# A change to a kernel

A Trainium2 kernel in Tile for eight cores. Each change is traced through the code before it is run; then its result is given, and at the end why.

## The inputs

From the reference program:

~~~python
kernel_name = 'mk_prb_d1_jaxref_r4_628b53'
~~~

The reference program's inputs, by name, type and shape, before any split over the cores:

~~~text
L0_attn_x: bfloat16 [4, 1024, 512]
L0_attn_Wq: bfloat16 [512, 512]
L0_attn_bq: bfloat16 [512]
L0_attn_Wk: bfloat16 [512, 512]
L0_attn_bk: bfloat16 [512]
L0_attn_Wv: bfloat16 [512, 512]
L0_attn_bv: bfloat16 [512]
L0_attn_Wo: bfloat16 [512, 512]
L0_attn_bo: bfloat16 [512]
L0_ffn_gate_w: bfloat16 [8, 512]
L0_ffn_w1: bfloat16 [8, 704, 512]
L0_ffn_w2: bfloat16 [8, 512, 352]
~~~

## The kernel

This version passes the check below.

~~~python
import contextlib
import numpy as np
import ml_dtypes
import concourse.bass as bass
from concourse import mybir
from concourse.libnrt import PhysicalAddress
from concourse.masks import make_identity
from concourse.replica_groups import get_dma_mask_from_physical, logical_to_physical_core_id
BF = mybir.dt.bfloat16
F32 = mybir.dt.float32
I32 = mybir.dt.int32
U32 = mybir.dt.uint32
I16 = mybir.dt.int16
AF = mybir.ActivationFunctionType
ALU = mybir.AluOpType
AX = mybir.AxisListType
CAP = 176
NS = 8 * CAP
SCALE = 1.0 / np.sqrt(32.0)
def input_shard_spec():
    return {
        "L0_attn_x": (("core_a", "core_b"), None, None),
        "L0_attn_Wq": ("hbm", None),
        "L0_attn_Wk": ("hbm", None),
        "L0_attn_Wv": ("hbm", None),
        "L0_attn_bq": ("hbm",),
        "L0_attn_bk": ("hbm",),
        "L0_attn_bv": ("hbm",),
    }
def _tables():
    bf = ml_dtypes.bfloat16
    pos = np.arange(1024)
    cq = np.zeros((128, 1024), np.float32)
    ck = np.zeros((128, 1024), np.float32)
    sel = np.zeros((2, 128, 9, 32), np.float32)
    cq[24] = 1.0
    ck[0] = (pos // 128) * 128
    ck[1] = pos % 128
    ck[2] = 1.0
    for j, src in enumerate([0, 1, 0, 1, 2, 2, 2, 2, 2, 2]):
        sel[:, src, 8, j] = 1.0
    for r in range(16):
        cq[25 + r] = np.where(r > pos // 64, -128.0, 0.0)
        ck[3 + r] = (pos // 64 == r) * 1.0
        sel[:, 25 + r, 0:8, 10 + r] = 1.0
        sel[:, 3 + r, 8, 10 + r] = 1.0
    for h in range(8):
        s = 2.0 ** (-0.5 * (h + 1))
        rem = -(s * pos.astype(np.float64))
        for j in range(3):
            piece = rem.astype(np.float32).astype(bf)
            cq[3 * h + j] = piece.astype(np.float32)
            rem = rem - piece.astype(np.float64)
        sh = np.float32(s).astype(bf).astype(np.float64)
        sl = np.float32(s - sh).astype(bf).astype(np.float64)
        for hf in range(2):
            f = 2.0 ** (-4 * hf)
            sel[hf, 24, h, 0:2] = sh * f
            sel[hf, 24, h, 2:4] = sl * f
            for j in range(3):
                sel[hf, 3 * h + j, h, 4 + j] = f
    return cq.astype(bf), ck.astype(bf), sel.reshape(2, 128, 288).astype(bf)
def _target(arm, r):
    rank = arm.logical % 8
    phys = logical_to_physical_core_id(arm.logical - rank + r)
    pa = PhysicalAddress.from_phys(phys)
    mask = get_dma_mask_from_physical(arm.pa.phys, phys)
    return dict(pid=pa.pnc, routing_id=pa.rid, dma_engine_mask=mask), bin(mask).count("1")
def kernel(tc, ins, outs):
    nc = tc.nc
    out = outs[0]
    x = ins["L0_attn_x"][0]
    w1 = ins["L0_ffn_w1"]
    w2 = ins["L0_ffn_w2"]
    cq_np, ck_np, sel_np = _tables()
    cq_d = nc.inline_tensor(cq_np, name="tab_cq")
    ck_d = nc.inline_tensor(ck_np, name="tab_ck")
    sel_d = nc.inline_tensor(sel_np, name="tab_sel")
    par_np = np.zeros((128, 4), np.float32)
    odd = (np.arange(128) // 32) % 2
    for ab in range(2):
        par_np[:, ab] = odd == ab
        par_np[:, 2 + ab] = np.where(odd == ab, SCALE, 1.0)
    par_d = nc.inline_tensor(par_np, name="tab_par")
    pid = nc.partition_id()
    hf = pid % 2
    fh = (pid + 1) % 2
    ET = mybir.EngineType
    with (
        tc.sbuf_pool(name="cst", bufs=1) as cst,
        tc.sbuf_pool(name="wk2", bufs=2) as wk2,
        tc.sbuf_pool(name="wk4", bufs=4) as wk4,
        tc.psum_pool(name="psS", bufs=2) as psS,
        tc.psum_pool(name="psO", bufs=1) as psO,
        tc.psum_pool(name="psM", bufs=3) as psM,
        tc.tile_pool(name="dr", bufs=1, space=bass.MemoryType.DRAM) as dr,
        contextlib.ExitStack() as ctx,
    ):
        ctx.enter_context(tc.manual_schedule())
        elym = tc.sbuf_pool(name="ely", bufs=1)
        ely = elym.__enter__()
        wsrc = cst.tile([128, 512], BF, name="wsrc")
        nc.vector.memset(wsrc[:], 0.0)
        gw = ely.tile([8, 512], BF, name="gw")
        nc.gpsimd.dma_start(out=gw[:], in_=ins["L0_ffn_gate_w"][:, :])
        xa = ely.tile([128, 8, 512], BF, name="xa")
        xv = x.rearrange("(i h p) e -> p h i e", h=2, p=128)
        nc.sync.dma_start(out=xa[:, 0:2].unsqueeze(1), in_=xv[:, bass.ds(hf, 1), 0:2])
        nc.scalar.dma_start(out=xa[:, 2:4].unsqueeze(1), in_=xv[:, bass.ds(hf, 1), 2:4])
        nc.sync.dma_start(out=xa[:, 4:6].unsqueeze(1), in_=xv[:, bass.ds(fh, 1), 0:2])
        nc.scalar.dma_start(out=xa[:, 6:8].unsqueeze(1), in_=xv[:, bass.ds(fh, 1), 2:4])
        wT = {}
        for nm in ("Wk", "Wq", "Wv"):
            wT[nm] = ely.tile([128, 4, 256], BF, name=f"{nm}T")
            nc.sync.dma_start_transpose(out=wT[nm][:], in_=ins[f"L0_attn_{nm}"][:, :])
        xe_d = dr.tile([3 * NS, 512], BF, name="xe_d")
        y_d = dr.tile([3 * NS, 512], BF, name="y_d")
        epst = cst.tile([128, 1], F32, name="epst")
        nc.vector.memset(epst[:], 1e-5)
        dmy = cst.tile([128, 1], F32, name="dmy")
        nc.scalar.activation(dmy[:], epst[:], AF.Sqrt)
        onesb = ely.tile([128, 128], BF, name="onesb")
        nc.vector.memset(onesb[:], 1.0)
        idt = cst.tile([128, 128], BF, name="idt")
        make_identity(nc, idt[:])
        bqk = ely.tile([128, 2, 2], BF, name="bqk")
        for w, nm in enumerate(("bq", "bk")):
            nc.gpsimd.dma_start(out=bqk[:, w, :], in_=ins[f"L0_attn_{nm}"].rearrange("(g p) -> p g", p=128))
        bvb = ely.tile([128, 256], BF, name="bvb")
        nc.gpsimd.dma_start(out=bvb[:], in_=ins["L0_attn_bv"].rearrange("(o d) -> o d", o=1).broadcast_to([128, 256]))
        bob = ely.tile([128, 512], BF, name="bob")
        nc.gpsimd.dma_start(out=bob[:], in_=ins["L0_attn_bo"].rearrange("(o d) -> o d", o=1).broadcast_to([128, 512]))
        ltri = ely.tile([128, 128], BF, name="ltri")
        cmask = cst.tile([128, 128], BF, name="cmask")
        nc.gpsimd.affine_select(out=ltri[:], in_=onesb[:], pattern=[[1, 128]], compare_op=ALU.is_gt, fill=0.0, base=0, channel_multiplier=-1)
        nc.gpsimd.affine_select(out=cmask[:], in_=onesb[:], pattern=[[1, 128]], compare_op=ALU.is_ge, fill=0.0, base=0, channel_multiplier=-1)
        iota8 = cst.tile([128, 8], F32, name="iota8")
        nc.gpsimd.iota(iota8[:], pattern=[[1, 8]], base=0, channel_multiplier=0, allow_small_or_imprecise_dtypes=True)
        V = cst.tile([128, 8, 8, 64], BF, name="V")
        nc.gpsimd.memset(V[:, :, :, 32:64], 0.0)
        nc.gpsimd.memset(V[:, :, :, 32:33], 1.0)
        ck = ely.tile([128, 1024], BF, name="ck")
        cq = ely.tile([128, 1024], BF, name="cq")
        nc.vector.memset(ck[:], 0.0)
        nc.vector.memset(cq[:], 0.0)
        par = cst.tile([128, 4], F32, name="par")
        nc.scalar.dma_start(out=par[:], in_=par_d[:, :])
        sel = ely.tile([128, 288], BF, name="sel")
        nc.scalar.dma_start(out=sel[:].unsqueeze(1), in_=sel_d.rearrange("h p c -> p h c")[:, bass.ds(hf, 1)])
        nc.scalar.dma_start(out=ck[0:32, :], in_=ck_d[0:32, :])
        nc.scalar.dma_start(out=cq[0:48, :], in_=cq_d[0:48, :])
        nc.sync.dma_start(out=xe_d[0:NS, :].rearrange("(p r) e -> p r e", p=128), in_=wsrc[:].unsqueeze(1).to_broadcast([128, 11, 512]))
        def warm(n):
            wp = psS.tile([128, 2, 512], F32, name="wm", tag="S")
            for _ in range(n):
                nc.tensor.matmul(wp[:, 0, :], lhsT=wsrc[:, 0:128], rhs=wsrc[:], start=True, stop=True)
        w1T = [None] * 8
        w2T = [None] * 8
        xeT = [None] * 8
        def load_expert(e):
            a = cst.tile([128, 4, 704], BF, name=f"w1T{e}")
            nc.sync.dma_start_transpose(out=a[:], in_=w1[e])
            b = cst.tile([128, 3, 512], BF, name=f"w2T{e}")
            if e < 7:
                v = w2.rearrange("e h i -> (e h i)")
                v = bass.AP(v.tensor, e * 512 * 352, [[352, 512], [1, 384]])
                nc.sync.dma_start_transpose(out=b[:], in_=v)
            else:
                nc.sync.dma_start_transpose(out=b[:, 0:2, :], in_=w2[e][:, 0:256])
                nc.sync.dma_start_transpose(out=b[:, 2:3, :], in_=w2[e][:, 224:352])
                nc.gpsimd.memset(b[0:32, 2, :], 0.0)
            w1T[e], w2T[e] = a, b
        def load_xe(e):
            a = cst.tile([128, 4, CAP], BF, name=f"xeT{e}")
            nc.sync.dma_start_transpose(out=a[:], in_=xe_d[CAP * e : CAP * e + CAP, :])
            xeT[e] = a
        for e in range(3):
            load_expert(e)
        warm(7)
        gps = psM.tile([128, 4, 8], BF, name="gps", tag="M")
        for k in range(4):
            nc.tensor.transpose(gps[:, k, :], gw[:, 128 * k : 128 * k + 128], idt[0:8, 0:8])
        st = ely.tile([128, 8, 6], F32, name="st")
        mv = ely.tile([128, 8, 2], F32, name="mv")
        rstd = cst.tile([128, 8], F32, name="rstd")
        xn = cst.tile([128, 8, 512], BF, name="xn")
        xoT = ely.tile([128, 4, 512], BF, name="xoT")
        def stats(*ts):
            for t in ts:
                nc.vector.bn_stats(st[:, t, :], xa[:, t, :])
            for t in ts:
                nc.vector.bn_aggr(mv[:, t, :], st[:, t, :])
        def norm_dve(*ts):
            for t in ts:
                nc.vector.tensor_scalar(out=xn[:, t, :], in0=xa[:, t, :], scalar1=mv[:, t, 0:1], scalar2=rstd[:, t : t + 1], op0=ALU.subtract, op1=ALU.mult)
        xnT = [cst.tile([128, 4, 2, 2, 128], BF, name=f"xnT{c}") for c in range(2)]
        def xn_transpose(t, copy):
            i = t % 4
            tp = psM.tile([128, 4, 128], BF, name="tp", tag="M")
            for k in range(4):
                nc.tensor.transpose(tp[:, k, :], xn[:, t, 128 * k : 128 * k + 128], idt[:])
            copy(xnT[i // 2][:, :, i % 2, bass.ds(hf if t < 4 else fh, 1), :], tp[:].unsqueeze(2))
        def xo_transpose(t):
            tp = psM.tile([128, 4, 128], BF, name="tp", tag="M")
            for k in range(4):
                nc.tensor.transpose(tp[:, k, :], xa[:, t, 128 * k : 128 * k + 128], idt[:])
            nc.scalar.copy(xoT[:, :, 128 * t : 128 * t + 128], tp[:])
        xo_transpose(0)
        xo_transpose(1)
        stats(0, 1)
        g0 = ely.tile([128, 4, 8], BF, name="g0")
        nc.vector.tensor_copy(g0[:], gps[:])
        gsp = psM.tile([128, 8], F32, name="gsp", tag="M")
        for k in range(4):
            nc.tensor.matmul(gsp[:], lhsT=onesb[:], rhs=g0[:, k, :], start=k == 0, stop=k == 3)
        gmean = ely.tile([128, 8], F32, name="gmean")
        nc.vector.tensor_scalar(out=gmean[:], in0=gsp[:], scalar1=1.0 / 512, scalar2=None, op0=ALU.mult)
        gcf = ely.tile([128, 4, 8], F32, name="gcf")
        nc.vector.tensor_tensor(gcf[:], g0[:], gmean[:].unsqueeze(1).to_broadcast([128, 4, 8]), op=ALU.subtract)
        gT = ely.tile([128, 4, 16], BF, name="gT")
        nc.vector.tensor_copy(gT[:, :, 0:8], gcf[:])
        nc.vector.tensor_tensor(gT[:, :, 8:16], gcf[:], gT[:, :, 0:8], op=ALU.subtract)
        xo_transpose(2)
        xo_transpose(3)
        stats(2, 3)
        nc.scalar.activation(rstd[:, 0:4], mv[:, 0:4, 1], AF.Sqrt, bias=epst[:], scale=1.0)
        lps = psM.tile([128, 4, 16], F32, name="lps", tag="M")
        for t in range(4):
            for k in range(4):
                nc.tensor.matmul(lps[:, t, :], lhsT=xoT[:, k, 128 * t : 128 * t + 128], rhs=gT[:, k, :], start=k == 0, stop=k == 3)
        warm(4)
        stats(4)
        nc.vector.reciprocal(rstd[:, 0:4], rstd[:, 0:4])
        norm_dve(0, 1, 2, 3)
        for t in range(4):
            xn_transpose(t, nc.scalar.copy)
        warm(6)
        stats(5, 6, 7)
        nc.scalar.activation(rstd[:, 4:8], mv[:, 4:8, 1], AF.Sqrt, bias=epst[:], scale=1.0)
        nc.scalar.activation(dmy[:], dmy[:], AF.Exp)
        nc.vector.reciprocal(rstd[:, 4:8], rstd[:, 4:8])
        norm_dve(4, 5, 6, 7)
        xn_transpose(4, nc.vector.tensor_copy)
        xn_transpose(5, nc.vector.tensor_copy)
        xn_transpose(6, nc.scalar.copy)
        xn_transpose(7, nc.scalar.copy)
        lg2 = ely.tile([128, 4, 16], F32, name="lg2")
        nc.vector.tensor_copy(lg2[:], lps[:])
        lg = ely.tile([128, 4, 8], F32, name="lg")
        nc.vector.tensor_tensor(lg[:], lg2[:, :, 0:8], lg2[:, :, 8:16], op=ALU.add)
        mx = cst.tile([128, 4, 8], F32, name="mx")
        mi = ely.tile([128, 4, 8], U32, name="mi")
        for t in range(4):
            nc.vector.max(mx[:, t, :], lg[:, t, :])
        for t in range(4):
            nc.vector.max_index(mi[:, t, :], mx[:, t, :], lg[:, t, :])
        ef = ely.tile([128, 4, 2], F32, name="ef")
        nc.vector.tensor_copy(ef[:], mi[:, :, 0:2])
        msk = ely.tile([128, 2, 4, 8], F32, name="msk")
        for j in range(2):
            nc.vector.tensor_tensor(msk[:, j], iota8[:].unsqueeze(1).to_broadcast([128, 4, 8]), ef[:, :, j : j + 1].to_broadcast([128, 4, 8]), op=ALU.is_equal)
        mb = ely.tile([128, 4, 8], BF, name="mb")
        nc.vector.tensor_tensor(mb[:], msk[:, 0], msk[:, 1], op=ALU.add)
        bqkf = ely.tile([128, 2, 2, 2], F32, name="bqkf")
        for w in range(2):
            for ab in range(2):
                pc = 2 + ab if w == 0 else ab
                nc.gpsimd.tensor_scalar(out=bqkf[:, w, ab, :], in0=bqk[:, w, :], scalar1=par[:, pc : pc + 1], scalar2=par[:, ab : ab + 1], op0=ALU.mult, op1=ALU.mult)
        QT = [cst.tile([128, 2, 1024], BF, name=f"QT{g}") for g in range(2)]
        KT = [cst.tile([128, 2, 1024], BF, name=f"KT{g}") for g in range(2)]
        def proj_mm(nm, g, half, wide=False):
            ctab = ck if nm == "Wk" else cq
            cs = slice(512 * half, 512 * half + 512)
            xh = xnT[half][:].rearrange("p k i h c -> p k (i h c)")
            if wide:
                pw = psS.tile([128, 2, 512], F32, name="pqw", tag="S")
                ps = [pw[:, 0, :], pw[:, 1, :]]
            else:
                ps = [psM.tile([128, 512], F32, name="pqk", tag="M")[:] for _ in range(2)]
            for k in range(4):
                for j in range(4):
                    nc.tensor.matmul(ps[j % 2][32 * j : 32 * j + 32, :], lhsT=wT[nm][:, k, 128 * g + 32 * j : 128 * g + 32 * j + 32], rhs=xh[:, k, :], start=k == 0, stop=k == 3, tile_position=(0, 32 * j))
            for j in range(4):
                ar = 32 * (j ^ 1)
                hsel = 4 * g + j if nm == "Wq" else 8
                nc.tensor.matmul(ps[j % 2][ar : ar + 32, :], lhsT=sel[:, 32 * hsel : 32 * hsel + 32], rhs=ctab[:, cs], start=True, stop=True, tile_position=(0, ar))
            return ps
        def proj_evict(ps, nm, g, half):
            cs = slice(512 * half, 512 * half + 512)
            for ab in range(2):
                if nm == "Wq":
                    nc.scalar.activation(QT[g][:, ab, cs], ps[ab], AF.Identity, bias=bqkf[:, 0, ab, g : g + 1], scale=par[:, 2 + ab : 3 + ab])
                else:
                    nc.vector.tensor_scalar(out=KT[g][:, ab, cs], in0=ps[ab], scalar1=bqkf[:, 1, ab, g : g + 1], scalar2=None, op0=ALU.add)
        def proj_chunk(nm, g, half):
            proj_evict(proj_mm(nm, g, half), nm, g, half)
        def v_chunk(t):
            ps = psM.tile([128, 256], F32, name="pv", tag="M")
            xh = xnT[t // 4][:].rearrange("p k i h c -> p k (i h c)")
            for k in range(4):
                nc.tensor.matmul(ps[:], lhsT=xh[:, k, 128 * (t % 4) : 128 * (t % 4) + 128], rhs=wT["Wv"][:, k, :], start=k == 0, stop=k == 3)
            nc.vector.tensor_tensor(V[:, t, :, 0:32], ps[:].rearrange("p (h d) -> p h d", h=8), bvb[:].rearrange("p (h d) -> p h d", h=8), op=ALU.add)
        pk = proj_mm("Wk", 0, 0, wide=True)
        pps = psM.tile([128, 4, 8], F32, name="pps", tag="M")
        for t in range(4):
            for s in range(t):
                nc.tensor.matmul(pps[:, t, :], lhsT=onesb[:], rhs=mb[:, s, :], start=s == 0, stop=False)
            nc.tensor.matmul(pps[:, t, :], lhsT=ltri[:], rhs=mb[:, t, :], start=t == 0, stop=True)
        pq = proj_mm("Wq", 0, 1, wide=True)
        pos = ely.tile([128, 2, 4, 8], F32, name="pos")
        for j in range(2):
            nc.vector.tensor_tensor(pos[:, j], msk[:, j], pps[:], op=ALU.mult)
        pj = ely.tile([128, 2, 4], F32, name="pj")
        nc.vector.reduce_sum(pj[:], pos[:], axis=AX.X)
        ov = ely.tile([128, 2, 4], F32, name="ov")
        row = ely.tile([128, 2, 4], F32, name="row")
        rowi = cst.tile([128, 2, 4], I32, name="rowi")
        nc.vector.scalar_tensor_tensor(out=row[:], in0=ef[:].rearrange("p t j -> p j t"), scalar=float(CAP), in1=pj[:], op0=ALU.mult, op1=ALU.add)
        for c in (CAP, 2 * CAP):
            nc.vector.tensor_scalar(out=ov[:], in0=pj[:], scalar1=float(c), scalar2=float(NS - CAP), op0=ALU.is_ge, op1=ALU.mult)
            nc.vector.tensor_tensor(row[:], row[:], ov[:], op=ALU.add)
        nc.vector.tensor_copy(rowi[:], row[:])
        proj_evict(pk, "Wk", 0, 0)
        scat = []
        for t in range(4):
            for j in range(2):
                si = nc.gpsimd.indirect_dma_start(out=xe_d[:], out_offset=bass.IndirectOffsetOnAxis(ap=rowi[:, j, t : t + 1], axis=0), in_=xn[:, t, :], in_offset=None)
                for p_ in scat:
                    tc.declare_no_dep(si.ins, p_.ins, reason="slot rows are distinct")
                scat.append(si)
        wts = cst.tile([128, 2, 4], F32, name="wts")
        ee = cst.tile([128, 4], F32, name="ee")
        nc.vector.tensor_tensor(ee[:], mx[:, :, 1], mx[:, :, 0], op=ALU.subtract)
        nc.vector.tensor_tensor(ee[:], ee[:], rstd[:, 0:4], op=ALU.mult)
        nc.scalar.activation(ee[:], ee[:], AF.Exp)
        proj_evict(pq, "Wq", 0, 1)
        xb = cst.tile([128, 4, 512], F32, name="xb")
        nc.gpsimd.tensor_tensor(xb[:], xa[:, 0:4], bob[:].unsqueeze(1).to_broadcast([128, 4, 512]), op=ALU.add)
        O2 = cst.tile([128, 8, 256], BF, name="O2")
        WoT = cst.tile([128, 4, 512], BF, name="WoT")
        hbuf = {}
        def expert_chunk(e, c):
            if c == 0:
                hbuf[e] = wk2.tile([128, 3, CAP], BF, name="h")
            h = hbuf[e]
            w3 = 96 if e < 7 else 128
            if c < 3:
                c0 = (0, 128, 352 - w3)[c]
                n = (128, 128, w3)[c]
                gu = psM.tile([128, 2, CAP], F32, name="gu", tag="M")
                for v in range(2):
                    for k in range(4):
                        nc.tensor.matmul(gu[0:n, v, :], lhsT=w1T[e][:, k, 352 * v + c0 : 352 * v + c0 + n], rhs=xeT[e][:, k, :], start=k == 0, stop=k == 3)
                th = wk4.tile([128, CAP], BF, name="th")
                nc.scalar.activation(th[0:n], gu[0:n, 0, :], AF.Tanh, scale=0.5)
                def rest():
                    ga = wk4.tile([128, CAP], BF, name="ga")
                    nc.vector.scalar_tensor_tensor(out=ga[0:n], in0=th[0:n], scalar=1.0, in1=gu[0:n, 0, :], op0=ALU.add, op1=ALU.mult)
                    nc.vector.tensor_tensor(h[0:n, c, :], ga[0:n], gu[0:n, 1, :], op=ALU.mult)
                rest()
                return
            for q in range(2):
                yp = psM.tile([88, 512], F32, name="yp", tag="M")
                for m in range(3):
                    n = 128 if m < 2 else w3
                    nc.tensor.matmul(yp[:], lhsT=h[0:n, m, 88 * q : 88 * q + 88], rhs=w2T[e][0:n, m, :], start=m == 0, stop=m == 2)
                ys = wk4.tile([88, 512], BF, name="ys", tag="row")
                if q == 0:
                    nc.vector.tensor_copy(ys[:], yp[:])
                else:
                    nc.scalar.copy(ys[:], yp[:])
                nc.sync.dma_start(out=y_d[CAP * e + 88 * q : CAP * e + 88 * q + 88, :], in_=ys[:])
        BLK = [(512, 512), (256, 256), (0, 256)]
        units = []
        for qb, (b0, bn) in enumerate(BLK):
            for hp in range(4):
                if qb == 0:
                    us = [[(kt, 0, 0)] for kt in range(5)] + [[(5, 128, 0), (7, 384, 384)], [(6, 256, 0)]]
                elif qb == 1:
                    us = [[(0, 0, 0), (1, 0, 256)], [(2, 0, 0), (3, 128, 256)]]
                else:
                    us = [[(0, 0, 0), (1, 128, 256)]]
                for n, u in enumerate(us):
                    units.append((qb, hp, n == 0, n == len(us) - 1, u))
        pts, ops_, obs = {}, {}, {}
        def emit_s(un):
            qb, hp, first, last, pieces = units[un]
            g, ab = hp // 2, hp % 2
            sp = psS.tile([128, 2, 512], F32, name="sp", tag="S")
            w = 0
            b0, bn = BLK[qb]
            for kt, q0, col in pieces:
                nq = bn - q0
                w = col + nq
                for j in range(2):
                    rows = slice(64 * j, 64 * j + 64)
                    nc.tensor.matmul(sp[:, j, col : col + nq], lhsT=KT[g][rows, ab, 128 * kt : 128 * kt + 128], rhs=QT[g][rows, ab, b0 + q0 : b0 + bn], start=True, stop=True)
            pt = wk4.tile([128, 2, 512], BF, name="pt")
            nc.scalar.activation(pt[:, :, 0:w], sp[:, :, 0:w], AF.Exp)
            pts[un] = pt
        def emit_mask(un):
            qb, hp, first, last, pieces = units[un]
            pt = pts[un]
            for kt, q0, col in pieces:
                if 128 * kt >= BLK[qb][0]:
                    nc.vector.tensor_tensor(pt[:, :, col : col + 128], pt[:, :, col : col + 128], cmask[:].unsqueeze(1).to_broadcast([128, 2, 128]), op=ALU.mult)
        def emit_pv(un):
            qb, hp, first, last, pieces = units[un]
            g, ab = hp // 2, hp % 2
            pt = pts.pop(un)
            if first:
                ops_[qb, hp] = psO.tile([128, 512], F32, name="op", tag="O")
            op = ops_[qb, hp]
            bn = BLK[qb][1]
            for pn, (kt, q0, col) in enumerate(pieces):
                for j in range(2):
                    hl = 4 * g + 2 * j + ab
                    nc.tensor.matmul(op[64 * j : 64 * j + 64, q0:bn], lhsT=V[:, kt, hl, :], rhs=pt[:, j, col : col + bn - q0], start=first and pn == 0, stop=last, tile_position=(0, 64 * j), skip_group_check=True)
            if last:
                ob = wk4.tile([128, 512], BF, name="ob")
                nc.vector.tensor_copy(ob[:, 0:bn], op[:, 0:bn])
                obs[qb, hp] = ob
        def finish(qb, hp):
            g, ab = hp // 2, hp % 2
            ob = obs.pop((qb, hp))
            nt = BLK[qb][1] // 128
            tp = psM.tile([128, 4, 2, 64], BF, name="tpo", tag="M")
            for n in range(nt):
                o = 128 * (2 * (n % 2) + n // 2 if nt == 4 else n)
                nc.tensor.transpose(tp[:, n].rearrange("p j d -> p (j d)"), ob[:, o : o + 128], idt[:])
            rc = wk4.tile([128, 4, 2, 1], F32, name="rc")
            nc.vector.reciprocal(rc[:, 0:nt], tp[:, 0:nt, :, 32:33])
            t0 = BLK[qb][0] // 128
            ov_ = O2[:, t0 : t0 + nt].rearrange("p q (g j a d) -> p q g j a d", g=2, j=2, a=2)[:, :, g, :, ab, :]
            nc.vector.tensor_tensor(ov_, tp[:, 0:nt, :, 0:32], rc[:, 0:nt].to_broadcast([128, nt, 2, 32]), op=ALU.mult)
        def gather_y(t):
            for j in range(2):
                nc.gpsimd.indirect_dma_start(out=xn[:, 2 * t + j, :], out_offset=None, in_=y_d[:], in_offset=bass.IndirectOffsetOnAxis(ap=rowi[:, j, t : t + 1], axis=0))
        def exchange(qb):
            n = BLK[qb][1] // 256
            t0 = BLK[qb][0] // 128
            for arm in tc.SwitchCoreId([ET.Pool], n=128):
                rank = arm.logical % 8
                h = rank % 2
                for dst, par_ in ((rank ^ 1, 1 - h), (rank, h)):
                    kw, _ = _target(arm, dst)
                    dst_ap = Ox[qb][:, h].rearrange("p i d -> p (i d)")
                    cc.remote_dma(dst_ap, O2[:, t0 + n * par_ : t0 + n * par_ + n].rearrange("p i d -> p (i d)"), remote_sem=cc.sems[4 + qb], **kw)
            cc.wait_inc(cc.sems[4 + qb], 32, acquire=[Ox[qb][:]])
        def project(i):
            tp = psM.tile([128, 4, 128], BF, name="tp", tag="M")
            for k in range(4):
                nc.tensor.transpose(tp[:, k, :], Ox[max(0, 2 - i)][:, k // 2, max(0, i - 2), 128 * (k % 2) : 128 * (k % 2) + 128], idt[:])
            oT = wk2.tile([128, 4, 128], BF, name="oT")
            nc.scalar.copy(oT[:], tp[:])
            wp = psM.tile([128, 512], F32, name="wp", tag="M")
            for j in range(2):
                nc.tensor.matmul(wp[:], lhsT=dg[:, j, i, :], rhs=xn[:, 2 * i + j, :], start=j == 0, stop=False)
            for k in range(4):
                nc.tensor.matmul(wp[:], lhsT=oT[:, k, :], rhs=WoT[:, k, :], start=False, stop=k == 3)
            nc.vector.tensor_tensor(res[:, i, :], wp[:], xb[:, i, :], op=ALU.add)
        def send(i):
            for arm in tc.SwitchCoreId([ET.Pool], n=128):
                rank = arm.logical % 8
                kw, n = _target(arm, 0)
                cc.remote_dma(fin[:, i, rank, :], res[:, i, :], remote_sem=cc.sems[i], **kw)
        def store(i):
            for arm in tc.SwitchCoreId([ET.Pool, ET.SP], n=128):
                rank = arm.logical % 8
                if rank == 0:
                    tot = sum(bin(get_dma_mask_from_physical(logical_to_physical_core_id(arm.logical + r), arm.pa.phys)).count("1") for r in range(8))
                    cc.wait_inc(cc.sems[i], tot, acquire=[fin[:, i]])
                    for h in range(2):
                        ov_ = out.rearrange("b (i h p) e -> p i h b e", i=4, h=2)[:, i, h]
                        nc.sync.dma_start(out=ov_, in_=fin[:, i].rearrange("p (b h) e -> p h b e", h=2)[:, h])
        NP = len(units) // 2
        order = [(e, c) for e in range(8) for c in range(3)]
        chunks = []
        for n, ec in enumerate(order):
            chunks.append(("e",) + ec)
            if n >= 4 and (n - 4) % 3 == 0:
                chunks.append(("e", (n - 4) // 3, 3))
        chunks.append(("e", 7, 3))
        assert len(chunks) == 32
        plan = {n: [] for n in range(NP)}
        plan[0] = [("p", "Wk", 0, 1), ("v", 4), ("v", 5)]
        plan[1] = [("v", 6), ("v", 7), ("p", "Wk", 1, 0)]
        plan[2] = [("p", "Wq", 1, 1), ("p", "Wk", 1, 1)]
        plan[3] = [("p", "Wq", 0, 0)]
        plan[4] = [("p", "Wq", 1, 0)]
        for n, k in zip(range(3, 14), (2, 2, 3, 3, 3, 3, 3, 3, 3, 3, 4)):
            for _ in range(k):
                plan[n].append(chunks.pop(0))
        def run(c):
            {"p": proj_chunk, "e": expert_chunk, "v": v_chunk}[c[0]](*c[1:])
        def attn_pair(n, pend):
            ch = plan[n]
            a, b = 2 * n, 2 * n + 1
            if n + 1 < NP:
                emit_s(a + 2)
                emit_s(b + 2)
            emit_pv(a)
            if units[b][2]:
                for c in ch[:1]:
                    run(c)
                ch = ch[1:]
            emit_pv(b)
            for c in ch[:1]:
                run(c)
            for qb, hp in pend:
                finish(qb, hp)
                if hp == 3:
                    exchange(qb)
            for c in ch[1:]:
                run(c)
            if n + 1 < NP:
                emit_mask(a + 2)
                emit_mask(b + 2)
            return [units[un][0:2] for un in (a, b) if units[un][3]]
        emit_s(0)
        emit_s(1)
        nc.vector.tensor_scalar(out=wts[:, 0], in0=ee[:], scalar1=1.0, scalar2=2.0, op0=ALU.add, op1=ALU.mult)
        nc.vector.reciprocal(wts[:, 0], wts[:, 0])
        nc.vector.tensor_tensor(wts[:, 1], wts[:, 0], ee[:], op=ALU.mult)
        dg = cst.tile([128, 2, 4, 128], BF, name="dg")
        for t in range(4):
            v_chunk(t)
        emit_mask(0)
        emit_mask(1)
        pend = []
        for n in range(NP):
            if n == 0:
                load_xe(0)
                load_xe(1)
                load_xe(2)
                load_expert(3)
                load_xe(3)
            if 1 <= n < 5:
                load_expert(n + 3)
                load_xe(n + 3)
            if n == 5:
                nc.sync.dma_start_transpose(out=WoT[:], in_=ins["L0_attn_Wo"][:, :])
                elym.__exit__(None, None, None)
                late = ctx.enter_context(tc.sbuf_pool(name="late", bufs=1))
                Ox = [late.tile([128, 2, bn // 256, 256], BF, name=f"Ox{n_}") for n_, (_, bn) in enumerate(BLK)]
                res = late.tile([128, 4, 512], BF, name="res")
                fin = late.tile([128, 4, 8, 512], BF, name="fin")
                cc = ctx.enter_context(tc.collective(replica_groups=[list(range(8))], shared_outs=[o[:] for o in Ox] + [fin[:]], sems=7))
            pend = attn_pair(n, pend)
            if n == 14:
                for t in (3, 2, 1, 0):
                    gather_y(t)
            if n in (16, 17):
                project(19 - n)
                send(19 - n)
            if n == 18:
                store(3)
                store(2)
                project(1)
                send(1)
            if 5 <= n < 9:
                for j in range(2):
                    nc.vector.tensor_scalar(out=dg[:, j, n - 5, :], in0=idt[:], scalar1=wts[:, j, n - 5 : n - 4], scalar2=None, op0=ALU.mult)
        for qb, hp in pend:
            finish(qb, hp)
            if hp == 3:
                exchange(qb)
        store(1)
        warm(8)
        project(0)
        send(0)
        store(0)
~~~

## The check

Each version is built for the chip and then run in the instruction-level simulator with its race detector on. The run must end, and the outputs must be finite and agree with the reference within bounds. A version can fail by a data race, a semaphore race, a deadlock, NaN or inf, wrong values, a read of memory that it has not written, or a refusal by the build. The simulator fills memory that was never written with NaN and refuses most reads of bytes that still belong to an earlier tile. Tile gives a tile its slot at its first write; tiles of one tag take their slots in the order in which the code first writes them, while other ready work may be reordered; a deadlock over slots is found when the kernel is built.

## Change 1, to the kernel above

~~~diff
--- before.py
+++ after.py
@@ -106,8 +106,8 @@
         xa = ely.tile([128, 8, 512], BF, name="xa")
         xv = x.rearrange("(i h p) e -> p h i e", h=2, p=128)
         nc.sync.dma_start(out=xa[:, 0:2].unsqueeze(1), in_=xv[:, bass.ds(hf, 1), 0:2])
-        nc.scalar.dma_start(out=xa[:, 2:4].unsqueeze(1), in_=xv[:, bass.ds(hf, 1), 2:4])
-        nc.sync.dma_start(out=xa[:, 4:6].unsqueeze(1), in_=xv[:, bass.ds(fh, 1), 0:2])
+        nc.scalar.dma_start(out=xa[:, 4:6].unsqueeze(1), in_=xv[:, bass.ds(fh, 1), 0:2])
+        nc.sync.dma_start(out=xa[:, 2:4].unsqueeze(1), in_=xv[:, bass.ds(hf, 1), 2:4])
         nc.scalar.dma_start(out=xa[:, 6:8].unsqueeze(1), in_=xv[:, bass.ds(fh, 1), 2:4])
         wT = {}
         for nm in ("Wk", "Wq", "Wv"):
@@ -205,62 +205,43 @@
             for k in range(4):
                 nc.tensor.transpose(tp[:, k, :], xa[:, t, 128 * k : 128 * k + 128], idt[:])
             nc.scalar.copy(xoT[:, :, 128 * t : 128 * t + 128], tp[:])
+        def inv_std(o):
+            v = mv[:].rearrange("p (s i) c -> p s i c", s=2)[:, :, o : o + 2, 1]
+            r = rstd[:].rearrange("p (s i) -> p s i", s=2)[:, :, o : o + 2]
+            nc.scalar.activation(r, v, AF.Sqrt, bias=epst[:], scale=1.0)
+            return r
         xo_transpose(0)
         xo_transpose(1)
         stats(0, 1)
+        stats(4, 5)
+        r_ = inv_std(0)
         g0 = ely.tile([128, 4, 8], BF, name="g0")
         nc.vector.tensor_copy(g0[:], gps[:])
+        nc.vector.reciprocal(r_, r_)
+        norm_dve(0, 4, 1, 5)
+        warm(6)
         gsp = psM.tile([128, 8], F32, name="gsp", tag="M")
         for k in range(4):
             nc.tensor.matmul(gsp[:], lhsT=onesb[:], rhs=g0[:, k, :], start=k == 0, stop=k == 3)
         gmean = ely.tile([128, 8], F32, name="gmean")
         nc.vector.tensor_scalar(out=gmean[:], in0=gsp[:], scalar1=1.0 / 512, scalar2=None, op0=ALU.mult)
+        xn_transpose(0, nc.scalar.copy)
+        xn_transpose(4, nc.scalar.copy)
+        xn_transpose(1, nc.vector.tensor_copy)
+        xn_transpose(5, nc.vector.tensor_copy)
         gcf = ely.tile([128, 4, 8], F32, name="gcf")
         nc.vector.tensor_tensor(gcf[:], g0[:], gmean[:].unsqueeze(1).to_broadcast([128, 4, 8]), op=ALU.subtract)
         gT = ely.tile([128, 4, 16], BF, name="gT")
         nc.vector.tensor_copy(gT[:, :, 0:8], gcf[:])
         nc.vector.tensor_tensor(gT[:, :, 8:16], gcf[:], gT[:, :, 0:8], op=ALU.subtract)
+        stats(2, 3)
+        stats(6, 7)
         xo_transpose(2)
         xo_transpose(3)
-        stats(2, 3)
-        nc.scalar.activation(rstd[:, 0:4], mv[:, 0:4, 1], AF.Sqrt, bias=epst[:], scale=1.0)
-        lps = psM.tile([128, 4, 16], F32, name="lps", tag="M")
-        for t in range(4):
-            for k in range(4):
-                nc.tensor.matmul(lps[:, t, :], lhsT=xoT[:, k, 128 * t : 128 * t + 128], rhs=gT[:, k, :], start=k == 0, stop=k == 3)
-        warm(4)
-        stats(4)
-        nc.vector.reciprocal(rstd[:, 0:4], rstd[:, 0:4])
-        norm_dve(0, 1, 2, 3)
-        for t in range(4):
-            xn_transpose(t, nc.scalar.copy)
-        warm(6)
-        stats(5, 6, 7)
-        nc.scalar.activation(rstd[:, 4:8], mv[:, 4:8, 1], AF.Sqrt, bias=epst[:], scale=1.0)
+        r_ = inv_std(2)
         nc.scalar.activation(dmy[:], dmy[:], AF.Exp)
-        nc.vector.reciprocal(rstd[:, 4:8], rstd[:, 4:8])
-        norm_dve(4, 5, 6, 7)
-        xn_transpose(4, nc.vector.tensor_copy)
-        xn_transpose(5, nc.vector.tensor_copy)
-        xn_transpose(6, nc.scalar.copy)
-        xn_transpose(7, nc.scalar.copy)
-        lg2 = ely.tile([128, 4, 16], F32, name="lg2")
-        nc.vector.tensor_copy(lg2[:], lps[:])
-        lg = ely.tile([128, 4, 8], F32, name="lg")
-        nc.vector.tensor_tensor(lg[:], lg2[:, :, 0:8], lg2[:, :, 8:16], op=ALU.add)
-        mx = cst.tile([128, 4, 8], F32, name="mx")
-        mi = ely.tile([128, 4, 8], U32, name="mi")
-        for t in range(4):
-            nc.vector.max(mx[:, t, :], lg[:, t, :])
-        for t in range(4):
-            nc.vector.max_index(mi[:, t, :], mx[:, t, :], lg[:, t, :])
-        ef = ely.tile([128, 4, 2], F32, name="ef")
-        nc.vector.tensor_copy(ef[:], mi[:, :, 0:2])
-        msk = ely.tile([128, 2, 4, 8], F32, name="msk")
-        for j in range(2):
-            nc.vector.tensor_tensor(msk[:, j], iota8[:].unsqueeze(1).to_broadcast([128, 4, 8]), ef[:, :, j : j + 1].to_broadcast([128, 4, 8]), op=ALU.is_equal)
-        mb = ely.tile([128, 4, 8], BF, name="mb")
-        nc.vector.tensor_tensor(mb[:], msk[:, 0], msk[:, 1], op=ALU.add)
+        nc.vector.reciprocal(r_, r_)
+        norm_dve(2, 3, 6, 7)
         bqkf = ely.tile([128, 2, 2, 2], F32, name="bqkf")
         for w in range(2):
             for ab in range(2):
@@ -301,12 +282,39 @@
                 nc.tensor.matmul(ps[:], lhsT=xh[:, k, 128 * (t % 4) : 128 * (t % 4) + 128], rhs=wT["Wv"][:, k, :], start=k == 0, stop=k == 3)
             nc.vector.tensor_tensor(V[:, t, :, 0:32], ps[:].rearrange("p (h d) -> p h d", h=8), bvb[:].rearrange("p (h d) -> p h d", h=8), op=ALU.add)
         pk = proj_mm("Wk", 0, 0, wide=True)
+        pq = proj_mm("Wq", 0, 0, wide=True)
+        proj_evict(pk, "Wk", 0, 0)
+        proj_evict(pq, "Wq", 0, 0)
+        lps = psM.tile([128, 4, 16], F32, name="lps", tag="M")
+        for t in range(4):
+            for k in range(4):
+                nc.tensor.matmul(lps[:, t, :], lhsT=xoT[:, k, 128 * t : 128 * t + 128], rhs=gT[:, k, :], start=k == 0, stop=k == 3)
+        lg2 = ely.tile([128, 4, 16], F32, name="lg2")
+        nc.vector.tensor_copy(lg2[:], lps[:])
+        lg = ely.tile([128, 4, 8], F32, name="lg")
+        nc.vector.tensor_tensor(lg[:], lg2[:, :, 0:8], lg2[:, :, 8:16], op=ALU.add)
+        mx = cst.tile([128, 4, 8], F32, name="mx")
+        mi = ely.tile([128, 4, 8], U32, name="mi")
+        for t in range(4):
+            nc.vector.max(mx[:, t, :], lg[:, t, :])
+        for t in range(4):
+            nc.vector.max_index(mi[:, t, :], mx[:, t, :], lg[:, t, :])
+        ef = ely.tile([128, 4, 2], F32, name="ef")
+        nc.vector.tensor_copy(ef[:], mi[:, :, 0:2])
+        msk = ely.tile([128, 2, 4, 8], F32, name="msk")
+        for j in range(2):
+            nc.vector.tensor_tensor(msk[:, j], iota8[:].unsqueeze(1).to_broadcast([128, 4, 8]), ef[:, :, j : j + 1].to_broadcast([128, 4, 8]), op=ALU.is_equal)
+        mb = ely.tile([128, 4, 8], BF, name="mb")
+        nc.vector.tensor_tensor(mb[:], msk[:, 0], msk[:, 1], op=ALU.add)
+        v_chunk(0)
+        v_chunk(1)
+        xn_transpose(2, nc.scalar.copy)
+        xn_transpose(6, nc.scalar.copy)
         pps = psM.tile([128, 4, 8], F32, name="pps", tag="M")
         for t in range(4):
             for s in range(t):
                 nc.tensor.matmul(pps[:, t, :], lhsT=onesb[:], rhs=mb[:, s, :], start=s == 0, stop=False)
             nc.tensor.matmul(pps[:, t, :], lhsT=ltri[:], rhs=mb[:, t, :], start=t == 0, stop=True)
-        pq = proj_mm("Wq", 0, 1, wide=True)
         pos = ely.tile([128, 2, 4, 8], F32, name="pos")
         for j in range(2):
             nc.vector.tensor_tensor(pos[:, j], msk[:, j], pps[:], op=ALU.mult)
@@ -320,7 +328,6 @@
             nc.vector.tensor_scalar(out=ov[:], in0=pj[:], scalar1=float(c), scalar2=float(NS - CAP), op0=ALU.is_ge, op1=ALU.mult)
             nc.vector.tensor_tensor(row[:], row[:], ov[:], op=ALU.add)
         nc.vector.tensor_copy(rowi[:], row[:])
-        proj_evict(pk, "Wk", 0, 0)
         scat = []
         for t in range(4):
             for j in range(2):
@@ -333,7 +340,6 @@
         nc.vector.tensor_tensor(ee[:], mx[:, :, 1], mx[:, :, 0], op=ALU.subtract)
         nc.vector.tensor_tensor(ee[:], ee[:], rstd[:, 0:4], op=ALU.mult)
         nc.scalar.activation(ee[:], ee[:], AF.Exp)
-        proj_evict(pq, "Wq", 0, 1)
         xb = cst.tile([128, 4, 512], F32, name="xb")
         nc.gpsimd.tensor_tensor(xb[:], xa[:, 0:4], bob[:].unsqueeze(1).to_broadcast([128, 4, 512]), op=ALU.add)
         O2 = cst.tile([128, 8, 256], BF, name="O2")
@@ -370,18 +376,15 @@
                 else:
                     nc.scalar.copy(ys[:], yp[:])
                 nc.sync.dma_start(out=y_d[CAP * e + 88 * q : CAP * e + 88 * q + 88, :], in_=ys[:])
-        BLK = [(512, 512), (256, 256), (0, 256)]
+        BLK = [(256, 256), (512, 256), (768, 256), (0, 256)]
         units = []
         for qb, (b0, bn) in enumerate(BLK):
             for hp in range(4):
-                if qb == 0:
-                    us = [[(kt, 0, 0)] for kt in range(5)] + [[(5, 128, 0), (7, 384, 384)], [(6, 256, 0)]]
-                elif qb == 1:
-                    us = [[(0, 0, 0), (1, 0, 256)], [(2, 0, 0), (3, 128, 256)]]
-                else:
-                    us = [[(0, 0, 0), (1, 128, 256)]]
+                kq = b0 // 128
+                us = [[(kt, 0, 0), (kt + 1, 0, 256)] for kt in range(0, kq, 2)] + [[(kq, 0, 0), (kq + 1, 128, 256)]]
                 for n, u in enumerate(us):
                     units.append((qb, hp, n == 0, n == len(us) - 1, u))
+        opb = psO.tile([128, 2, 256], F32, name="op", tag="O")
         pts, ops_, obs = {}, {}, {}
         def emit_s(un):
             qb, hp, first, last, pieces = units[un]
@@ -409,7 +412,7 @@
             g, ab = hp // 2, hp % 2
             pt = pts.pop(un)
             if first:
-                ops_[qb, hp] = psO.tile([128, 512], F32, name="op", tag="O")
+                ops_[qb, hp] = opb[:, (4 * qb + hp) % 2]
             op = ops_[qb, hp]
             bn = BLK[qb][1]
             for pn, (kt, q0, col) in enumerate(pieces):
@@ -417,18 +420,18 @@
                     hl = 4 * g + 2 * j + ab
                     nc.tensor.matmul(op[64 * j : 64 * j + 64, q0:bn], lhsT=V[:, kt, hl, :], rhs=pt[:, j, col : col + bn - q0], start=first and pn == 0, stop=last, tile_position=(0, 64 * j), skip_group_check=True)
             if last:
-                ob = wk4.tile([128, 512], BF, name="ob")
+                ob = wk4.tile([128, 256], BF, name="ob")
                 nc.vector.tensor_copy(ob[:, 0:bn], op[:, 0:bn])
                 obs[qb, hp] = ob
         def finish(qb, hp):
             g, ab = hp // 2, hp % 2
             ob = obs.pop((qb, hp))
             nt = BLK[qb][1] // 128
-            tp = psM.tile([128, 4, 2, 64], BF, name="tpo", tag="M")
+            tp = psM.tile([128, 2, 2, 64], BF, name="tpo", tag="M")
             for n in range(nt):
-                o = 128 * (2 * (n % 2) + n // 2 if nt == 4 else n)
+                o = 128 * n
                 nc.tensor.transpose(tp[:, n].rearrange("p j d -> p (j d)"), ob[:, o : o + 128], idt[:])
-            rc = wk4.tile([128, 4, 2, 1], F32, name="rc")
+            rc = wk4.tile([128, 2, 2, 1], F32, name="rc")
             nc.vector.reciprocal(rc[:, 0:nt], tp[:, 0:nt, :, 32:33])
             t0 = BLK[qb][0] // 128
             ov_ = O2[:, t0 : t0 + nt].rearrange("p q (g j a d) -> p q g j a d", g=2, j=2, a=2)[:, :, g, :, ab, :]
@@ -450,7 +453,7 @@
         def project(i):
             tp = psM.tile([128, 4, 128], BF, name="tp", tag="M")
             for k in range(4):
-                nc.tensor.transpose(tp[:, k, :], Ox[max(0, 2 - i)][:, k // 2, max(0, i - 2), 128 * (k % 2) : 128 * (k % 2) + 128], idt[:])
+                nc.tensor.transpose(tp[:, k, :], Ox[(i - 1) % 4][:, k // 2, 0, 128 * (k % 2) : 128 * (k % 2) + 128], idt[:])
             oT = wk2.tile([128, 4, 128], BF, name="oT")
             nc.scalar.copy(oT[:], tp[:])
             wp = psM.tile([128, 512], F32, name="wp", tag="M")
@@ -483,14 +486,17 @@
         chunks.append(("e", 7, 3))
         assert len(chunks) == 32
         plan = {n: [] for n in range(NP)}
-        plan[0] = [("p", "Wk", 0, 1), ("v", 4), ("v", 5)]
-        plan[1] = [("v", 6), ("v", 7), ("p", "Wk", 1, 0)]
-        plan[2] = [("p", "Wq", 1, 1), ("p", "Wk", 1, 1)]
-        plan[3] = [("p", "Wq", 0, 0)]
-        plan[4] = [("p", "Wq", 1, 0)]
-        for n, k in zip(range(3, 14), (2, 2, 3, 3, 3, 3, 3, 3, 3, 3, 4)):
+        plan[0] = [("p", "Wk", 1, 0), ("p", "Wq", 1, 0)]
+        plan[1] = [("v", 2), ("v", 3)]
+        plan[2] = [("p", "Wq", 0, 1)]
+        plan[3] = [("p", "Wk", 0, 1), ("v", 4), ("v", 5)]
+        plan[4] = [("p", "Wq", 1, 1)]
+        plan[5] = [("p", "Wk", 1, 1), ("v", 6)]
+        plan[6] = [("v", 7)]
+        for n, k in zip(range(5, 15), (1, 2, 3, 3, 3, 4, 4, 4, 4, 4)):
             for _ in range(k):
                 plan[n].append(chunks.pop(0))
+        assert not chunks
         def run(c):
             {"p": proj_chunk, "e": expert_chunk, "v": v_chunk}[c[0]](*c[1:])
         def attn_pair(n, pend):
@@ -509,7 +515,7 @@
                 run(c)
             for qb, hp in pend:
                 finish(qb, hp)
-                if hp == 3:
+                if hp == 3 and qb:
                     exchange(qb)
             for c in ch[1:]:
                 run(c)
@@ -523,8 +529,8 @@
         nc.vector.reciprocal(wts[:, 0], wts[:, 0])
         nc.vector.tensor_tensor(wts[:, 1], wts[:, 0], ee[:], op=ALU.mult)
         dg = cst.tile([128, 2, 4, 128], BF, name="dg")
-        for t in range(4):
-            v_chunk(t)
+        xn_transpose(3, nc.scalar.copy)
+        xn_transpose(7, nc.scalar.copy)
         emit_mask(0)
         emit_mask(1)
         pend = []
@@ -538,26 +544,27 @@
             if 1 <= n < 5:
                 load_expert(n + 3)
                 load_xe(n + 3)
-            if n == 5:
+            if n == 7:
                 nc.sync.dma_start_transpose(out=WoT[:], in_=ins["L0_attn_Wo"][:, :])
                 elym.__exit__(None, None, None)
                 late = ctx.enter_context(tc.sbuf_pool(name="late", bufs=1))
                 Ox = [late.tile([128, 2, bn // 256, 256], BF, name=f"Ox{n_}") for n_, (_, bn) in enumerate(BLK)]
                 res = late.tile([128, 4, 512], BF, name="res")
                 fin = late.tile([128, 4, 8, 512], BF, name="fin")
-                cc = ctx.enter_context(tc.collective(replica_groups=[list(range(8))], shared_outs=[o[:] for o in Ox] + [fin[:]], sems=7))
+                cc = ctx.enter_context(tc.collective(replica_groups=[list(range(8))], shared_outs=[o[:] for o in Ox] + [fin[:]], sems=8))
             pend = attn_pair(n, pend)
+            if n == 7:
+                exchange(0)
             if n == 14:
-                for t in (3, 2, 1, 0):
+                for t in (1, 2, 3, 0):
                     gather_y(t)
-            if n in (16, 17):
-                project(19 - n)
-                send(19 - n)
-            if n == 18:
-                store(3)
-                store(2)
+            if n == 17:
                 project(1)
                 send(1)
+            if n == 18:
+                project(2)
+                send(2)
+                store(1)
             if 5 <= n < 9:
                 for j in range(2):
                     nc.vector.tensor_scalar(out=dg[:, j, n - 5, :], in0=idt[:], scalar1=wts[:, j, n - 5 : n - 4], scalar2=None, op0=ALU.mult)
@@ -565,8 +572,11 @@
             finish(qb, hp)
             if hp == 3:
                 exchange(qb)
-        store(1)
-        warm(8)
+        project(3)
+        send(3)
+        store(2)
+        warm(4)
         project(0)
         send(0)
+        store(3)
         store(0)
~~~

### Trace

1. The hunks, in the diff's order.
- `xa` loads: the second and third DMAs swap place; same bytes.
- Front: `inv_std(o)` takes strided columns of `mv`/`rstd`. Statistics run over t = 0,1,4,5, then 2,3,6,7. `gsp`, the transposes (tag "M"), `warm(6)` (tag "S") and the `lps` logits move.
- After `v_chunk`'s definition: `pq` becomes Wq half 0. Both evictions move up. `lps` to `mb` move here, with `v_chunk(0)`, `v_chunk(1)` and the transposes of 2 and 6.
- `BLK` gets four blocks of 256, `units` is rebuilt, and `opb` replaces the per-group `psO` tiles.
- `ob`, `tpo`, `rc` shrink; `project` indexes `Ox[(i - 1) % 4]`.
- `plan` is rewritten. The `for t in range(4): v_chunk(t)` loop goes, replaced by transposes of 3 and 7.
- Pool `ely` closes at n == 7, `sems=8`, and exchange, project, send and store move.

2. `inv_std`. `(s i)` with s=2 splits 8 into 2 by 4. o=0 gives columns 0,1,4,5 and o=2 gives 2,3,6,7. `stats(0, 1)` and `stats(4, 5)` come before `inv_std(0)`, and `stats(2, 3)`, `stats(6, 7)` before `inv_std(2)`. All of `rstd[:, 0:4]` is therefore written before `ee` reads it. The swapped loads still cover `xa[:, 0:8]`.

3. `xnT` halves. `xn_transpose(t)` writes `xnT[i // 2]` with i = t % 4, so `xnT[0]` needs t = 0,1,4,5. All four are emitted before `proj_mm("Wk", 0, 0, wide=True)`. `xnT[1]` needs 2,6 (before `pps`) and 3,7 (before the loop), and its first reader is `plan[2]`'s `("p", "Wq", 0, 1)`. Names and writers match.

4. Can the three "M" slots lock? First writes in order: `gps`, xo(0), xo(1), `gsp`. The last needs the `g0` copy, which on the Vector queue follows only memsets and statistics. xn(0) and xn(4) need the ScalarE copies of xo(0) and xo(1), queued earlier. For xn(1), `gmean`, which precedes it, frees a slot, and for xn(5), xn(0)'s copy does. No cycle appears. Tag "S" alternates warm, warm, `pk`, `pq`, `sp`, `sp`, and both evictions precede `emit_s(0)`.

5. `opb`. 2 * 256 * 4 = 2048 bytes, one bank; psS 4 + psO 1 + psM 3 = 8 banks. Does a `start=True` in one half spoil the other? The Trainium skill, "PSUM — Partial Sum Buffer", says such a matmul clears the written bits of the whole bank over the quadrants it writes, but not the data. Groups run one after another: `emit_pv` finishes (qb, hp) before the next `first`, so the other half only holds finished sums. The first piece has q0 = 0 and covers all 256 columns, so later pieces accumulate. VectorE's `ob` copy and the next group share a bank, but they are in one tile, and Tile orders same-bank accesses of two engines within a tensor.

6. `units` by hand. qb 0: b0 = 256, kq = 2, so `range(0, 2, 2)` gives [(0,0,0),(1,0,256)], followed by [(2,0,0),(3,128,256)]: 2 units per hp. qb 1: kq = 4, 3 units. qb 2: kq = 6, 4 units. qb 3: kq = 0, 1 unit. Total 4 * 10 = 40, NP = 20. In every piece col + nq ≤ 512.

7. KT and QT ahead of `emit_s`. Units 0 to 3 (hp 0,1) use g = 0, half 0, from `pk` and `pq`. Unit 4 (hp 2, g = 1) is emitted inside `attn_pair(1)`; `plan[0]` holds Wk 1 0 and Wq 1 0. Unit 8 (qb 1) is emitted in `attn_pair(3)`, with Wq 0 1 in `plan[2]`. Unit 10 (kt 4,5) comes in `attn_pair(4)`, with Wk 0 1 in `plan[3]`. Unit 14 (g = 1) comes in `attn_pair(6)`, with Wq 1 1 in `plan[4]`; unit 16 needs Wk 1 1, in `plan[5]`. These all close.

8. V ahead of `emit_pv`. Written before the loop: `V[:, :, :, 32:64]` and `32:33` by memset, and columns 0:32 of t = 0 and 1 by `v_chunk(0)`, `v_chunk(1)`. The removed loop was the writer of t = 2 and 3. Who writes them now? Only `plan[1] = [("v", 2), ("v", 3)]`.

9. Trip n = 0: a = 0, b = 1. `emit_pv(0)` reads kt 0,1, which are written. `units[1][2]` is False, since unit 1 is n = 1 of hp 0, so no chunk runs between. `emit_pv(1)` has pieces kt = 2 and 3 and issues `lhsT=V[:, kt, hl, :]`, all 64 columns of `V[:, 2, 0]`, `V[:, 2, 2]` and the same heads of kt 3. Columns 0:32 of those have no earlier writer. `plan[0]` would not help even later in the trip: it holds only projections.

10. Could reordering save it? `v_chunk(2)` stands later in the program than the read, so tracking gives a write-after-read edge, making the write wait for the matmul. `cst` has bufs=1, and `V` is a single tile with no other write to columns 0:32.

11. Trip n = 1: units 2,3; `units[3][2]` is False, so `emit_pv(3)` also precedes `v_chunk(2)`. The first two head pairs of block 0 both read unwritten V. From n = 2 on, V 2 and 3 exist. V 4,5 come at n = 3 for unit 10 (trip 5). V 6,7 come by n = 6, while their first reader is unit 23 (trip 11). The fault is confined to t = 2,3.

12. The rest, briefly. Expert counts 1+2+3+3+3+4*5 = 32, last at n = 14, before `gather_y`. The last `ely` readers, Wv and `bvb`, run in `plan[6]`, before the exit at 7. `Ox` is 4 * 1 KiB, the same total as before. `sems[4 + qb]` reaches 7 with `sems=8`. `project(1)` reads Ox[0], 2 reads 1, 3 reads 2, 0 reads 3, matching the blocks. exchange(2) runs in trip 18, before `project(3)`.

13. Weighing. One fault was found, certain on every schedule: `emit_pv(1)` in the first trip multiplies by `V[:, 2:4, ..., 0:32]`, never written at that point. NaN in block 0's outputs would be the consequence, but the unwritten read is met first. The forecast is failure by a read of never-written memory, with NaN as the nearest alternative label.

Verdict before the run: it reads memory that it has not written, or goes out of bounds (chance of passing: 3 in 100).

### Result

The version read memory that it had not written, or went out of bounds.

~~~text
concourse.bass_interp.WorkerFailure: Worker process crashed during simulation: 1 (exit code 1), 2 (exit code 1), 3 (exit code 1), 4 (exit code 1), 5 (exit code 1), 6 (exit code 1), 7 (exit code 1), 8 (exit code 1)
Worker 1 raised RuntimeError: Attempt to read data for sbuf tensor V_167 (id: 22) accessed memory that's partially uninitialized
(The other workers' errors are in this exception's `raised`, and on stderr.)
~~~

## Trying a fix

Steps 8 and 9 of the trace found this fault. The `sbuf tensor V_167` is the tile `V`, and `partially uninitialized` fits its memset columns 32:64 beside unwritten columns 0:32. The repair must write tiles 2 and 3 before trip 0; the place of the removed loop suffices.

~~~diff
--- before.py
+++ after.py
@@ -488,5 +488,4 @@
         plan = {n: [] for n in range(NP)}
         plan[0] = [("p", "Wk", 1, 0), ("p", "Wq", 1, 0)]
-        plan[1] = [("v", 2), ("v", 3)]
         plan[2] = [("p", "Wq", 0, 1)]
         plan[3] = [("p", "Wk", 0, 1), ("v", 4), ("v", 5)]
@@ -532,4 +531,6 @@
         xn_transpose(3, nc.scalar.copy)
         xn_transpose(7, nc.scalar.copy)
+        v_chunk(2)
+        v_chunk(3)
         emit_mask(0)
         emit_mask(1)
~~~

Both chunks read only `xnT[0]`, complete after the transposes of 0, 4, 1 and 5, and now precede every `emit_pv`. Their two `M` tiles follow the transposes of 3 and 7, whose ScalarE copies free slots; no cycle appears. `plan[1]` stays an empty list, which `attn_pair` accepts. No tile is added, so space is unchanged. The remaining risk is a fault hidden behind the first, in the shared `opb` bank, the earlier exchange or the late stores. Chance of passing: 85 in 100.

The patched version passed the check.

The pass confirms that `V` is written before `emit_pv(1)`; it was not run on a chip. The patch cures the fault and gives up only the deferral of these two chunks. "before trip 0" is too strict: between `emit_pv(a)` and `emit_pv(b)` of trip 0 would do. The forecast's "whose ScalarE copies free slots" is half true: the first chunk takes the slot of `pps`, freed by VectorE's reads, the second that of transpose 3.

## Why change 1 failed

The check sets the rule: SBUF must be written before it is read, and `lhsT=V[:, kt, hl, :]` takes all 64 columns. Before the change, the loop `for t in range(4): v_chunk(t)` wrote tiles 0 to 3 ahead of `emit_mask(0)` and of every `emit_pv`. A chip would be harmed (not run): by the code's order, those matmuls would multiply by whatever SBUF held, giving wrong attention sums for the first two head pairs of block 0.

The trace in hindsight. The forecast was right, and steps 8 and 9 decided it; step 11 rightly adds unit 3. Recounted: 2 + 3 + 4 + 1 = 10 units per head pair, 40 in all, NP = 20; expert chunks 1 + 2 + 3 + 3 + 3 + 20 = 32; V 6, 7 are first read by unit 23, in trip 11. The patched version keeps the shared `opb` bank, the slot order on tag "M" ahead of the two moved chunks and the later `ely` exit, and passes, in line with steps 4, 5 and 12.

To carry over. When attention query blocks are reordered and producer chunks move into a per-trip plan, list for each early unit the key tiles it reads and confirm that each tile's V chunk is emitted before that unit's PV matmul, not merely in the same or next trip.
